# Linear layer plus factorization-machine interaction, with Strassen-style matrix products

A Trainium2 kernel in Tile, and a series of changes to it. Each change is traced through the code, then its result is given.

The kernel computes `x @ lin_w.T + lin_b` first and parks it in DRAM, then walks 22 column groups of the weight. For each group seven Strassen-type outer products are formed, each by `tree` (seven inner products) or, for indices in `HK` in the 24-wide groups, by `wide_tree` (twenty); their results are combined in `oa`, `ob` and `c`, squared and reduced over the embedding axis. Sums of squared weights collect in `w2_sum` for a last matmul with -0.5 times the squared input. All work but the load of `bias` is first recorded in `Plan`, where each op lists the atoms (column segments or PSUM banks) it reads and writes; `order` then places ops on engines, an op becoming eligible only once all its dependencies are placed. The instructions are emitted in that order, and the waits between engines are derived from it.

## The reference

~~~python
import numpy as np
import jax
import jax.numpy as jnp
def _softmax(x, axis=-1):
    return jax.nn.softmax(x, axis=axis)
def _gelu(x):
    return jax.nn.gelu(x, approximate=True)
def _silu(x):
    return jax.nn.silu(x)
def _sigmoid(x):
    return jax.nn.sigmoid(x)
def _layernorm(x, axis=-1, eps=1e-5):
    m = jnp.mean(x, axis=axis, keepdims=True)
    v = jnp.var(x, axis=axis, keepdims=True)
    return (x - m) / jnp.sqrt(v + eps)
def _scatter_add(tgt, idx, src, axis=0):
    return tgt.at[idx].add(src)
def _segment_sum(src, seg, n):
    return jax.ops.segment_sum(src, seg, n)
kernel_name = 'mk_rec_standalone_d1_rec_572006'
def setup_inputs(seed: int = 0):
    np.random.seed(seed)
    _w = jnp.asarray
    def _rec_inputs():
        import jax
        import jax.numpy as jnp
        _rk = jax.random.key(seed)
        r_x = -0.000520686 + 1.00062 * jax.random.normal(jax.random.fold_in(_rk, 1), (1024, 512), jnp.float32)
        return r_x
    r_x = _rec_inputs()
    def _L0_rec_setup():
        import jax, jax.numpy as jnp
        import numpy as np
        FEATURE_SIZE = 512
        MODEL_SIZE = 512
        EMBEDDING_SIZE = 64
        BATCH = 4096
        key = jax.random.key(seed)
        k_x, k_w, k_lw, k_lb = jax.random.split(key, 4)
        x = jax.random.normal(k_x, (BATCH, FEATURE_SIZE), dtype=jnp.float32)
        weight = jax.random.uniform(k_w, (EMBEDDING_SIZE, FEATURE_SIZE, MODEL_SIZE), dtype=jnp.float32)
        bound = 1.0 / np.sqrt(FEATURE_SIZE)
        lin_w = jax.random.uniform(k_lw, (MODEL_SIZE, FEATURE_SIZE), dtype=jnp.float32, minval=-bound, maxval=bound)
        lin_b = jax.random.uniform(k_lb, (MODEL_SIZE,), dtype=jnp.float32, minval=-bound, maxval=bound)
        return {'x': x, 'weight': weight, 'lin_w': lin_w, 'lin_b': lin_b}
    _L0_rec_all = _L0_rec_setup()
    _L0_rec_in = {k: v for k, v in _L0_rec_all.items() if k in ('weight', 'lin_w', 'lin_b', )}
    del _L0_rec_all
    return {
        "r_x": r_x,
        "L0_rec_weight": _L0_rec_in["weight"],
        "L0_rec_lin_w": _L0_rec_in["lin_w"],
        "L0_rec_lin_b": _L0_rec_in["lin_b"],
    }
def reference(r_x, L0_rec_weight, L0_rec_lin_w, L0_rec_lin_b):
    import jax
    import jax.numpy as jnp
    def _L0_rec_ref(x, weight, lin_w, lin_b):
        import jax, jax.numpy as jnp
        import numpy as np
        FEATURE_SIZE = 512
        MODEL_SIZE = 512
        EMBEDDING_SIZE = 64
        BATCH = 4096
        out_lin = x @ lin_w.T + lin_b
        xv = jnp.einsum('bf,efm->bem', x, weight)
        zp = jnp.einsum('bf,efm->bem', jnp.square(x), jnp.square(weight))
        interaction = 0.5 * jnp.sum(jnp.square(xv) - zp, axis=1)
        return out_lin + interaction
    y = _L0_rec_ref(r_x, L0_rec_weight, L0_rec_lin_w, L0_rec_lin_b)
    return y
~~~

## The kernel

This version passes the check below.

~~~python
import heapq
from collections import defaultdict
from contextlib import ExitStack
from types import SimpleNamespace
import concourse.bass as bass
import concourse.tile as tile
from concourse import mybir
from concourse.bass import ts
from concourse._compat import with_exitstack
F32 = mybir.dt.float32
AF = mybir.ActivationFunctionType
ALU = mybir.AluOpType
AX = mybir.AxisListType
P = 128
SEG = 128
ORDER = (1, 6, 2, 7, 4, 5, 3)
HK = ()
SLOT = {1: 0, 7: 1, 2: 2, 4: 3, 5: 4, 6: 5, 3: 6}
PLACE = {5: -6, 3: -2, 1: 0, 6: 3, 2: 4, 7: 6, 4: 9}
HSLOT = {
    19: 0, 11: 1, 12: 2, 17: 3, 2: 4, 0: 5, 10: 6, 14: 7, 7: 8, 4: 9, 16: 10, 9: 11,
    15: 12, 5: 13, 1: 14, 18: 15, 3: 16, 8: 17, 13: 18, 6: 19,
}
HSEQ = (17, 10, 0, 19, 7, 4, 6, 3, 14, 16, 9, 1, 18, 11, 12, 8, 2, 15, 5, 13)
HLEAD = 0
TBUF = 3
SPARE = 15.0
AHEAD = 20.0
PE, DVE, ACT, POOL, SP = "PE", "DVE", "ACT", "POOL", "SP"
def groups(n_m):
    return [16, 16] + [24] * ((n_m - 32) // 24)
class Plan:
    HOP = 0.18
    def __init__(self):
        self.ops = []
        self.writer = {}
        self.readers = defaultdict(list)
    def add(self, costs, emit, reads=(), writes=(), key=None, land=0.0, both=False):
        op = SimpleNamespace(
            n=len(self.ops), costs=costs, emit=emit, key=key, land=land,
            deps=set(), succ=[], latest=None, end=None, both=both,
        )
        for r in reads:
            if r in self.writer:
                op.deps.add(self.writer[r])
        for w in writes:
            op.deps.update(self.readers[w])
            if w in self.writer:
                op.deps.add(self.writer[w])
        for r in reads:
            self.readers[r].append(op.n)
        for w in writes:
            self.writer[w], self.readers[w] = op.n, []
        op.deps.discard(op.n)
        op.after = max((self.ops[d].after for d in op.deps), default=-1e9)
        if key is not None:
            op.key = op.after = max(key, op.after + 1e-6)
        self.ops.append(op)
    def order(self, spare=SPARE):
        ops = self.ops
        chain = sorted((o for o in ops if o.key is not None), key=lambda o: o.key)
        t = 0.0
        for o in chain:
            o.latest = t
            t += o.costs[PE]
        for o in reversed(ops):
            for d in o.deps:
                ops[d].succ.append(o.n)
            o.waits = [ops[d] for d in o.deps if o.key is None or ops[d].key is None]
        waiting = [len(o.succ) for o in ops]
        stack = [o for o in ops if not o.succ]
        while stack:
            o = stack.pop()
            latest = t if o.latest is None else o.latest
            cost = min(o.costs.values()) + o.land + self.HOP
            for x in o.succ:
                if o.key is None or ops[x].key is None:
                    latest = min(latest, ops[x].latest - cost)
            o.latest = latest
            for d in o.deps:
                waiting[d] -= 1
                if not waiting[d]:
                    stack.append(ops[d])
        left = [len(o.deps) for o in ops]
        pending = {e: set() for e in (PE, ACT, DVE, POOL, SP)}
        free = dict.fromkeys(pending, 0.0)
        running = dict.fromkeys(pending)
        times = [self.HOP]
        done, late = [], 0.0
        def release(o):
            for e in o.costs:
                pending[e].add(o.n)
        def ready(o):
            return max([0.0] + [d.end for d in o.waits]) + self.HOP
        def longer(e, by):
            free[e] += by
            running[e].end += by
            heapq.heappush(times, free[e])
            heapq.heappush(times, running[e].end + self.HOP)
        for o in ops:
            if not left[o.n]:
                release(o)
        def pick(e, now):
            if e == PE:
                able = [n for n in pending[e]
                        if ops[n].latest < now - late + AHEAD and ready(ops[n]) <= now + 1e-6]
                return ops[min(able, key=lambda n: ops[n].key)] if able else None
            at = {n: ready(ops[n]) for n in pending[e]}
            for n in sorted((n for n in at if at[n] <= now + 1e-6),
                            key=lambda n: (ops[n].latest, n)):
                o = ops[n]
                if len(o.costs) > 1 and e == DVE and o.latest + late - now > spare:
                    continue
                until = now + o.costs[e]
                if not any(
                    now + 1e-6 < at[u] < until - 0.2
                    and ops[u].latest < o.latest
                    and ops[u].latest + late < until + 0.1
                    for u in at
                ):
                    return o
            return None
        while len(done) < len(ops):
            now = heapq.heappop(times)
            moved = True
            while moved:
                moved = False
                for e in pending:
                    if free[e] > now + 1e-6:
                        continue
                    o = pick(e, now)
                    if o is None:
                        continue
                    moved = True
                    if e == PE:
                        late = max(late, now - o.latest)
                    cost = o.costs[e]
                    if e == DVE and o.both and free[POOL] > now + 0.1:
                        over = free[POOL] - now
                        cost += 0.9 * over
                        longer(POOL, 0.35 * over)
                    elif e == POOL and free[DVE] > now + 0.1 and running[DVE].both:
                        over = free[DVE] - now
                        cost += 0.5 * over
                        longer(DVE, 0.9 * over)
                    free[e] = now + cost
                    running[e] = o
                    o.end = free[e] + o.land
                    heapq.heappush(times, free[e])
                    heapq.heappush(times, o.end + self.HOP)
                    for f in o.costs:
                        pending[f].discard(o.n)
                    done.append((o, e))
                    for x in o.succ:
                        left[x] -= 1
                        if not left[x]:
                            release(ops[x])
        return done
class Reg:
    def __init__(self, tile, off, n, *outer):
        self.tile, self.off, self.n, self.outer = tile, off, n, outer
        self.size = n
        offs = [off]
        for step, count in outer:
            self.size *= count
            offs = [o + step * k for o in offs for k in range(count)]
        unit = tile.unit
        self.atoms = tuple(sorted({
            (tile.name, a) for o in offs for a in range(o // unit, (o + n - 1) // unit + 1)
        }))
    @property
    def ap(self):
        t = self.tile.ap
        free = [list(x) for x in self.outer] + [[1, self.n]]
        return bass.AP(tensor=t.tensor, offset=t.offset + self.off, ap=[list(t.ap[0])] + free)
@with_exitstack
def kernel_body(
    ctx: ExitStack,
    tc: tile.TileContext,
    xT: bass.AP,
    weight: bass.AP,
    lin_wT: bass.AP,
    lin_b: bass.AP,
    out: bass.AP,
):
    nc = tc.nc
    B = xT.shape[1]
    F = xT.shape[0]
    M = out.shape[1]
    E = weight.shape[0] // (F * M)
    NB, NK, KH, N = B // P, F // P, F // P // 2, 512
    H, Q = B // 2, B // 4
    GROUPS = groups(M)
    WIDE = max(GROUPS) // 2 * E
    V = WIDE // 3
    sb = ctx.enter_context(tc.tile_pool(name="sb", bufs=1))
    dram = ctx.enter_context(
        tc.tile_pool(name="dram", bufs=1, space=bass.MemoryType.DRAM)
    )
    ps = ctx.enter_context(
        tc.tile_pool(name="ps", bufs=1, space=bass.MemoryType.PSUM)
    )
    ctx.enter_context(tc.manual_schedule())
    buf = {}
    def make(name, size, pool=sb, unit=SEG):
        t = pool.tile([P, size], F32, tag=name, name=name)
        buf[name] = SimpleNamespace(name=name, ap=t[:, :], unit=unit, size=size, psum=pool is ps)
        return name
    def reg(name, off=0, n=None, *outer):
        t = buf[name]
        return Reg(t, off, t.size - off if n is None else n, *outer)
    def ring(names):
        state = [0]
        def take():
            state[0] += 1
            return names[(state[0] - 1) % len(names)]
        return take
    for i in range(1, 8):
        make(f"X{i}", 20 * P if i in HK else 7 * Q)
    for q in ("w11", "w12", "w21", "w22a", "w22b", "T1a", "T1b", "T2"):
        make(q, KH * WIDE)
    make("oa", 4 * WIDE)
    make("ob", 4 * WIDE)
    make("c", 4 * WIDE)
    t_ring = ring([make(f"t{k}", 12 * V) for k in range(TBUF)])
    p5_ring = ring([make(f"p5_{k}", WIDE) for k in range(2)])
    p53_ring = ring([make(f"p53_{k}", WIDE) for k in range(2)])
    wsq_ring = ring([make(f"wsq{k}", WIDE) for k in range(2)])
    for name in ("b1", "b3", "b2_0", "b2_1"):
        make(name, 2 * N, ps, N)
    b2_ring = ring(["b2_0", "b2_1"])
    acc_ring = ring([make(f"acc{k}", NB * max(GROUPS), sb, 4) for k in range(2)])
    make("w2_sum", NK * M, sb, 4)
    make("bias", M)
    acc_dram = dram.tile([P, NB, M], F32, tag="accd", name="accd")
    lin_dram = dram.tile([P, NB, M], F32, tag="lind", name="lind")
    plan = Plan()
    engines = {DVE: nc.vector, POOL: nc.gpsimd}
    MM = 0.0034 + 0.8550 / N
    def mm_cost(n):
        return 0.0034 + 2 * 0.42665 * n / N
    def tt(o, a, b, sub=False, only=None):
        psum = a.tile.psum or b.tile.psum
        costs = {DVE: 0.08 + 1.06 * o.size / 1024}
        if not psum:
            costs[POOL] = 0.14 + 2.19 * o.size / 1024
        def emit(e):
            f = engines[e].tensor_sub if sub else engines[e].tensor_add
            f(o.ap, a.ap, b.ap)
        plan.add({e: c for e, c in costs.items() if only in (None, e)}, emit,
                 a.atoms + b.atoms, o.atoms, both=not psum)
    def copy(o, i, negative=False):
        def emit(_):
            if negative:
                nc.scalar.activation(o.ap, i.ap, AF.Copy, scale=-1.0)
            else:
                nc.scalar.copy(o.ap, i.ap)
        plan.add({ACT: 0.19 + 0.00083 * o.size}, emit, i.atoms, o.atoms)
    def square(o, i):
        plan.add({ACT: 0.22 + 0.00083 * o.size},
                 lambda _: nc.scalar.activation(o.ap, i.ap, AF.Square), i.atoms, o.atoms)
    def reduce(o, i, writes):
        def emit(_):
            x = i.ap
            if len(x.shape) == 3:
                x = x.rearrange("p a (m e) -> p a m e", e=E)
            else:
                x = x.rearrange("p (m e) -> p m e", e=E)
            nc.vector.tensor_reduce(o, x, axis=AX.X, op=ALU.add)
        plan.add({DVE: 0.08 + 1.06 * i.size / 1024}, emit, i.atoms, writes)
    def dma(o, i, reads, writes, cost=2.4, land=1.5, queue=nc.sync):
        plan.add({SP: cost}, lambda _: queue.dma_start(o, i), reads, writes, land=land)
    def dma_add(o, i, rows, reads, writes):
        token = ("token", len(plan.ops))
        def emit(_):
            nc.gpsimd.dma_start(o, i, accum_op=ALU.add)
        cost = 2.9 * rows / 1024
        plan.add({POOL: 1.0}, emit, reads + writes, writes + (token,), land=cost + 2.5)
        plan.add({SP: cost}, None, (token,), ())
    def mm(o, x, w, start, key):
        plan.add(
            {PE: mm_cost(w.n) * len(o)},
            lambda _: [
                nc.tensor.matmul(a.ap, b.ap, w.ap, start=start, stop=True,
                                 skip_group_check=True)
                for a, b in zip(o, x)
            ],
            sum((r.atoms for r in (*x, w, *o)), ()), sum((r.atoms for r in o), ()), key=key,
        )
    x_src = xT.rearrange("(p k) b -> p k b", k=NK)
    lw_src = lin_wT.rearrange("(p k) m -> p k m", k=NK)
    nc.gpsimd.dma_start(reg("bias").ap, lin_b.partition_broadcast(P))
    def x_in(h, q, r=None):
        n = (h * 2 + q) * 2
        name, off = ("oa", n * H) if n < 6 else ("ob", (n - 6) * H)
        return reg(name, off, KH * H) if r is None else reg(name, off + r * H, H)
    for k in range(NK):
        q, r = divmod(k, KH)
        for h in range(2):
            o = x_in(h, q, r)
            dma(o.ap, x_src[:, k, ts(h, H)], (), o.atoms, 1.2, 2.0,
                nc.sync if h == 0 else nc.scalar)
        o = reg("ob", KH * H + k * M, M)
        dma(o.ap, lw_src[:, k, :], (), o.atoms, 1.2, 2.0)
    lin_banks = ["b1", "b3", "b2_0", "b2_1"]
    for k in range(NK):
        q, r = divmod(k, KH)
        for g, bank in enumerate(lin_banks):
            x = x_in(g // 2, q, r)
            w = reg("ob", KH * H + k * M, M)
            def emit(_, k=k, g=g, bank=bank, x=x, w=w):
                for j in range(2):
                    nc.tensor.matmul(
                        reg(bank, j * N, N).ap, x.ap[:, ts((g * 2 + j) % (NB // 2), P)], w.ap,
                        start=(k == 0), stop=(k == NK - 1),
                    )
            plan.add({PE: 2 * mm_cost(N)}, emit, x.atoms + w.atoms, reg(bank).atoms,
                     key=-1000 + 4 * k + g)
    for g, bank in enumerate(lin_banks):
        name, off = ("c", g * 2 * M) if g < 3 else ("w22b", 0)
        for j in range(2):
            tt(reg(name, off + j * M, M), reg(bank, j * N, N), reg("bias"))
        o = reg(name, off, 2 * M)
        dma(lin_dram[:, ts(g, 2), :].rearrange("p a m -> p (a m)"), o.ap, o.atoms, (("lin", g),))
    def x_block(i):
        return reg(f"X{i}", 0, 4 * Q)
    for i, a in ((1, (0, 0)), (2, (0, 1)), (4, (1, 1))):
        copy(x_block(i), x_in(*a))
    def minus_both(o, a, b):
        plan.add(
            {DVE: 0.08 + 1.06 * o.size / 1024},
            lambda _: nc.vector.scalar_tensor_tensor(
                o.ap, a.ap, -1.0, b.ap, ALU.mult, ALU.subtract
            ),
            a.atoms + b.atoms, o.atoms, both=True,
        )
    tt(x_block(5), x_in(1, 1), x_in(1, 0), True)
    minus_both(x_block(6), x_block(5), x_in(0, 0))
    tt(x_block(7), x_in(0, 0), x_in(1, 0), True)
    minus_both(x_block(3), x_in(0, 1), x_block(6))
    for i in ORDER:
        a11, a21, a12, a22, s1, s2, s4 = (reg(f"X{i}", s * Q, Q) for s in range(7))
        for o, a, b, sub in ((s1, a21, a22, 0), (s2, s1, a11, 1), (s4, a12, s2, 1), (a21, a11, a21, 1)):
            tt(o, a, b, sub)
    def widen(i):
        def x(slot, *outer):
            return reg(f"X{i}", slot * P, P, *outer)
        def pair(slot):
            return x(slot, (P, 2))
        def both(slot):
            return x(slot, (0, 2))
        tt(pair(2), pair(0), pair(2), True)
        tt(pair(8), both(3), pair(5), True)
        tt(pair(10), pair(1), both(3), True)
        tt(pair(12), pair(5), pair(1), True)
        tt(pair(14), both(7), pair(5), True)
        tt(x(7), x(7), x(3), True)
        minus_both(x(16), x(0), x(5))
        tt(x(17), x(4), x(5))
        tt(x(18), x(0), x(4), True)
        tt(x(19), x(0), x(6), True)
        tt(x(4), x(6), x(4), True)
        tt(x(1), x(0), x(1))
        tt(x(2), x(2), x(0), True)
    QUAD = ("w11", "w12", "w21", "w22")
    def w(g, q):
        return q + "ab"[g % 2] if q in ("w22", "T1") else q
    base = [0]
    for mg in GROUPS:
        base.append(base[-1] + mg)
    def source(g, q):
        iw = GROUPS[g] // 2 * E
        lo = base[g] * F * E + q * P * KH * iw
        return weight[lo:lo + P * KH * iw].rearrange("(p x) -> p x", p=P)
    def load(g, names):
        iw = GROUPS[g] // 2 * E
        for name, q in names:
            for k in range(KH):
                o = reg(name, k * iw, iw)
                dma(o.ap, source(g, q)[:, k * iw:(k + 1) * iw], (), o.atoms, 2.4 * iw / 1024)
    def outer_sum(g, which):
        o, i = {
            1: (w(g, "T1"), None), 2: ("T2", w(g, "T1")), 3: ("w12", w(g, "w22")), 4: ("w21", "T2"),
        }[which]
        n = KH * GROUPS[g] // 2 * E
        o = reg(o, 0, n)
        if i is None:
            dma_add(o.ap, source(g, 0), n, (), o.atoms)
        else:
            dma_add(o.ap, reg(i, 0, n).ap, n, reg(i, 0, n).atoms, o.atoms)
    def w_squares(g, q):
        row, col = divmod(QUAD.index(q), 2)
        mi = GROUPS[g] // 2
        for k in range(KH):
            i, sq = reg(w(g, q), k * mi * E, mi * E), reg(wsq_ring(), 0, mi * E)
            square(sq, i)
            o = reg("w2_sum", (row * KH + k) * M + base[g] + col * mi, mi)
            reduce(o.ap, sq, o.atoms)
    def finish(g, i, r, row, m):
        half, col = {2: (0, 0), 3: (0, 1), 4: (1, 0), 5: (1, 1)}[i]
        mg = GROUPS[g]
        n = r.n // E
        o = reg(acc_name[g], (half * 4 + row) * mg + col * mg // 2 + m, n,
                *(((mg, r.outer[0][1]),) if r.outer else ()))
        square(r, r)
        reduce(o.ap, r, o.atoms)
    ADDEND = {6: "oa", 2: "oa", 7: "ob", 4: "oa", 3: "ob"}
    TARGET = {1: "oa", 6: "ob", 2: "oa", 7: "oa", 3: "ob", 4: "c"}
    RHS = {1: "w11", 2: "w21", 3: "w22", 4: "w21", 5: "T1", 6: "T2", 7: "w12"}
    acc_name = {}
    def tree(time, g, i):
        iw = GROUPS[g] // 2 * E
        n = iw // 2
        r = w(g, RHS[i])
        b11, b12, b21, b22 = (reg(r, k * iw + c * n, n) for k in range(KH) for c in range(2))
        tn = t_ring()
        t = {k: reg(tn, (k - 1) * n, n) for k in range(1, 5)}
        for o, a, b in ((t[1], b12, b11), (t[2], b22, t[1]), (t[3], b22, b12), (t[4], b21, t[2])):
            tt(o, a, b, True, POOL)
        rhs = {1: b11, 2: b21, 3: b22, 4: t[4], 5: t[1], 6: t[2], 7: t[3]}
        pair = 2 * mm_cost(n)
        def product(p, bank, first):
            mm([reg(bank, j * N, n) for j in range(2)],
               [reg(f"X{i}", SLOT[p] * Q + j * P, P) for j in range(2)],
               rhs[p], first, time + PLACE[p] * pair)
        def whole(bank):
            return reg(bank, 0, n, (N, 2))
        def part(name, pos):
            q, cc = divmod(pos, 2)
            return reg(name, 2 * q * WIDE + cc * n, n, (WIDE, 2))
        def small(name):
            return reg(name, 0, n, (n, 2))
        def end(name, pos):
            q, cc = divmod(pos, 2)
            finish(g, i, part(name, pos), 2 * q, cc * n // E)
        def outer_psum(bank, pos):
            if i == 1:
                copy(part("oa", pos), whole(bank))
            elif i == 5:
                for o in ("oa", "ob"):
                    tt(part(o, pos), part(o, pos), whole(bank))
                end("oa", pos)
            else:
                tt(part(TARGET[i], pos), whole(bank), part(ADDEND[i], pos))
                if i in (2, 4, 3):
                    end(TARGET[i], pos)
        def outer_sbuf(bank, p, pos):
            if i == 1:
                tt(part("oa", pos), whole(bank), small(p))
            elif i == 5:
                tt(small(p), whole(bank), small(p))
                for o in ("oa", "ob"):
                    tt(part(o, pos), part(o, pos), small(p))
                end("oa", pos)
            else:
                a, o = part(ADDEND[i], pos), part(TARGET[i], pos)
                z = small(p) if TARGET[i] == ADDEND[i] else o
                tt(z, whole(bank), small(p))
                tt(o, z, a)
                if i in (2, 4, 3):
                    end(TARGET[i], pos)
        b2, p5, p53 = b2_ring(), p5_ring(), p53_ring()
        product(5, "b3", True)
        copy(small(p5), whole("b3"))
        product(3, "b3", False)
        copy(small(p53), whole("b3"))
        product(1, "b1", True)
        copy(whole(b2), whole("b1"))
        product(6, b2, False)
        outer_sbuf(b2, p53, 1)
        product(2, "b1", False)
        outer_psum("b1", 0)
        product(7, b2, False)
        outer_sbuf(b2, p5, 3)
        product(4, b2, False)
        outer_psum(b2, 2)
        return 14 * mm_cost(n)
    def wide_tree(time, g, i, fresh_bank):
        iw = GROUPS[g] // 2 * E
        r = w(g, RHS[i])
        def bk(k, c):
            return reg(r, k * iw + (2 - c) * V, V)
        def cols(k):
            return reg(r, k * iw, V, (2 * V, 2))
        def twice(x):
            return Reg(x.tile, x.off, x.n, (0, 2))
        tn = t_ring()
        def t(k, count=1):
            return reg(tn, k * V, V, *(((V, 2),) if count == 2 else ()))
        sums = (
            (t(9), bk(0, 1), bk(1, 1), 0),
            (t(0, 2), cols(0), twice(bk(0, 1)), 1),
            (t(2, 2), t(0, 2), twice(bk(1, 1)), 1),
            (t(4, 2), t(2, 2), cols(1), 0),
            (t(11), bk(1, 0), bk(1, 2), 0),
            (t(8), t(11), bk(1, 1), 1),
            (t(6, 2), t(0, 2), twice(t(8)), 0),
            (t(10), t(6), bk(0, 0), 0),
        )
        for o, a, b, sub in sums:
            tt(o, a, b, sub, POOL)
        rhs = {
            0: t(4), 10: t(5), 17: t(9), 19: t(10), 7: t(2), 16: bk(0, 2), 15: t(0),
            1: bk(1, 2), 4: t(3), 9: bk(0, 0), 5: t(1), 18: bk(1, 0), 14: bk(1, 1),
            3: t(6), 8: bk(1, 0), 13: t(8), 6: t(7), 2: bk(1, 2), 11: bk(0, 0), 12: bk(0, 2),
        }
        fresh, main = fresh_bank, b2_ring()
        aux = "b2_1" if main == "b2_0" else "b2_0"
        bank = {"T": (fresh, 0), "U": (fresh, 1), "Q": (main, 0), "S": (main, 1),
                "R": (aux, 0), "V": (aux, 1)}
        cost = mm_cost(V)
        def h(b, half=None):
            name, k = bank[b]
            return reg(name, k * N, 2 * V) if half is None else reg(name, k * N + half * V, V)
        def product(p, b, half, first=False):
            mm([h(b, half)], [reg(f"X{i}", HSLOT[p] * P, P)], rhs[p], first,
               time + (HSEQ.index(p) - HLEAD) * cost)
        def cell(name, m, c):
            return reg(name, m * WIDE + (2 - c) * V, V)
        def cells(name, m, c, m2, c2):
            x, y = cell(name, m, c), cell(name, m2, c2)
            return reg(name, x.off, V, (y.off - x.off, 2))
        pn, qn = p5_ring(), p53_ring()
        pp, p19, n5 = reg(pn, 0, 2 * V), reg(pn, 2 * V, V), reg(qn, 0, V)
        if i == 5:
            outs = (("oa", "oa"), ("ob", "ob"))
        else:
            outs = ((TARGET[i], ADDEND.get(i)),)
        def leave(b, half, at, extra=None, sub=False, extra_sub=False):
            x = h(b, half)
            for o, a in outs:
                f = cell if len(at) == 2 else cells
                d = f(o, *at)
                if a is None:
                    if extra is not None:
                        tt(d, x, extra, extra_sub)
                    else:
                        copy(d, x, sub)
                elif extra is None:
                    tt(d, f(a, *at), x, sub)
                else:
                    tt(d, f(a, *at), extra, extra_sub)
                    tt(d, d, x, sub)
        product(17, "U", 0, True)
        copy(Reg(h("Q").tile, h("Q").off, V, (V, 2)), twice(h("U", 0)))
        product(10, "T", 1, True)
        product(0, "T", 0)
        copy(h("S"), h("T"))
        copy(pp, h("T"))
        product(19, "U", 1)
        copy(p19, h("U", 1))
        product(7, "Q", 0)
        product(4, "Q", 1)
        copy(h("R"), h("Q"))
        product(6, "S", 1)
        product(3, "S", 0)
        tt(h("S", 1), h("S", 1), p19, True)
        copy(h("V"), h("S"), True)
        product(14, "U", 0)
        leave("U", 0, (3, 1))
        product(16, "Q", 0)
        product(9, "Q", 1)
        leave("Q", None, (1, 2, 2, 0), pp)
        product(1, "R", 0)
        product(18, "R", 1)
        leave("R", None, (3, 2, 3, 0), pp)
        product(11, "V", 0)
        product(12, "V", 1)
        if ADDEND.get(i) is None and i != 5:
            leave("V", 0, (1, 0), p19, extra_sub=True)
            leave("V", 1, (2, 2))
        else:
            for o, a in outs:
                at = (1, 0, 2, 2)
                if o == a:
                    tt(cell(o, 1, 0), cell(o, 1, 0), p19, True)
                tt(cells(o, *at), cells(a, *at), h("V"))
                if o != a:
                    tt(cell(o, 1, 0), cell(o, 1, 0), p19, True)
        product(8, "S", 0)
        product(2, "S", 1)
        copy(n5, h("S", 1))
        leave("S", 0, (0, 0), p19)
        leave("S", 1, (0, 2), sub=True)
        product(15, "Q", 0)
        product(5, "Q", 1)
        leave("Q", None, (1, 1, 2, 1))
        product(13, "S", 0)
        leave("S", 0, (0, 1), n5, extra_sub=True)
        if i in (2, 4, 5, 3):
            for m in (3, 1, 2, 0):
                finish(g, i, reg(outs[0][0], m * WIDE, iw), m, 0)
        return 20 * cost
    time, fresh = 0.0, "b1"
    for g, mg in enumerate(GROUPS):
        acc_name[g] = acc_ring()
        load(g, (("w11", 0), ("w12", 1), (w(g, "T1"), 1), ("T2", 3)))
        outer_sum(g, 1)
        outer_sum(g, 2)
        load(g, ((w(g, "w22"), 3), ("w21", 2)))
        w_squares(g, "w12")
        for i in ORDER:
            if i == 1:
                w_squares(g, "w11")
            if i == 2:
                w_squares(g, "w21")
            if i == 7:
                outer_sum(g, 3)
            if i == 4:
                outer_sum(g, 4)
            if i == 5:
                w_squares(g, "w22")
            hk = i in HK and mg == max(GROUPS)
            if hk and GROUPS[g - 1] != mg:
                widen(i)
            if hk:
                fresh = "b1" if fresh == "b3" else "b3"
                time += wide_tree(time, g, i, fresh)
            else:
                fresh = "b1"
                time += tree(time, g, i)
        if g + 1 < len(GROUPS):
            o = reg(acc_name[g], 0, NB * mg)
            dma(acc_dram[:, :, base[g]:base[g + 1]], o.ap.rearrange("p (b m) -> p b m", b=NB),
                o.atoms, (("accd", g),), 1.0)
    last = len(GROUPS) - 1
    edge, mg = base[last], GROUPS[last]
    def area(name):
        return reg(name, 0, 2 * N)
    xe = {(0, 0): area("w11"), (0, 1): area("X1"), (1, 0): area("T2"), (1, 1): area("X6")}
    acc_all = [area(n) for n in (w(last + 1, "w22"), "X2", "w12", "X7")]
    lin_all = [area(n) for n in ("w21", "X4", w(last, "T1"), "X5")]
    def view(r, lo=0, hi=M):
        return r.ap.rearrange("p (a m) -> p a m", a=2)[:, :, lo:hi]
    for (h, q), x in xe.items():
        dma(view(x), x_src[:, ts(q, KH), ts(h, H)], (), x.atoms)
        plan.add(
            {DVE: 1.24},
            lambda _, x=x: nc.vector.scalar_tensor_tensor(
                x.ap, x.ap, -0.5, x.ap, ALU.mult, ALU.mult
            ),
            x.atoms, x.atoms,
        )
    for g in range(4):
        dma(view(acc_all[g], 0, edge), acc_dram[:, ts(g, 2), 0:edge],
            tuple(("accd", k) for k in range(last)), acc_all[g].atoms)
        dma(view(lin_all[g]), lin_dram[:, ts(g, 2), :], (("lin", g),), lin_all[g].atoms)
    def add_acc(g, lo, hi, a, reads):
        r = lin_all[g]
        plan.add(
            {DVE: 0.15 + 1.09 * 2 * (hi - lo) / 1024},
            lambda _: nc.vector.scalar_tensor_tensor(
                view(r, lo, hi), a, 0.5, view(r, lo, hi), ALU.mult, ALU.add
            ),
            reads + r.atoms, r.atoms,
        )
    for g in range(4):
        add_acc(g, 0, edge, view(acc_all[g], 0, edge), acc_all[g].atoms)
    for g in range(4):
        r = reg(acc_name[last], g * 2 * mg, 2 * mg)
        add_acc(g, edge, M, r.ap.rearrange("p (a m) -> p a m", a=2), r.atoms)
    out_dst = out.rearrange("(n p) m -> p n m", p=P)
    for g, bank in enumerate(("b3", "b1", "b2_0", "b2_1")):
        h = g // 2
        for j in range(2):
            def emit(_, bank=bank, g=g, h=h, j=j):
                for k in range(NK):
                    nc.tensor.matmul(
                        reg(bank, j * N, N).ap,
                        view(xe[h, k // KH])[:, k % KH, ts((g * 2 + j) % (NB // 2), P)],
                        reg("w2_sum", k * M, M).ap,
                        start=(k == 0), stop=(k == NK - 1),
                    )
            plan.add({PE: 4 * mm_cost(N)}, emit,
                     xe[h, 0].atoms + xe[h, 1].atoms + reg("w2_sum").atoms,
                     reg(bank, j * N, N).atoms, key=1e6 + 2 * g + j)
            o = Reg(acc_all[g].tile, j * M, M)
            tt(o, reg(bank, j * N, N), Reg(lin_all[g].tile, j * M, M))
            dma(out_dst[:, g * 2 + j, :], o.ap, o.atoms, ())
    for op, engine in plan.order():
        if op.emit:
            op.emit(engine)
def kernel(r_x, L0_rec_weight, L0_rec_lin_w, L0_rec_lin_b):
    import numpy as np
    import concourse.bacc as bacc
    from concourse.bass_utils import run_bass_kernel_spmd
    w = np.asarray(L0_rec_weight)
    n_e, n_f, n_m = w.shape
    p, n_k = 128, n_f // 128
    parts, m0 = [], 0
    for mg in groups(n_m):
        part = w[:, :, m0:m0 + mg].reshape(n_e, p, 2, n_k // 2, 2, mg // 2)
        parts.append(part.transpose(2, 4, 1, 3, 5, 0).reshape(-1))
        m0 += mg
    arrays = {
        "xT": np.ascontiguousarray(np.asarray(r_x).T),
        "weight": np.concatenate(parts),
        "lin_wT": np.ascontiguousarray(np.asarray(L0_rec_lin_w).T),
        "lin_b": np.ascontiguousarray(L0_rec_lin_b),
    }
    nc = bacc.Bacc("TRN2", target_bir_lowering=False, num_devices=1)
    args = [
        nc.dram_tensor(n, a.shape, F32, kind="ExternalInput").ap()
        for n, a in arrays.items()
    ]
    shape = (arrays["xT"].shape[1], arrays["lin_wT"].shape[1])
    args.append(nc.dram_tensor("out", shape, F32, kind="ExternalOutput").ap())
    with tile.TileContext(nc) as tc:
        kernel_body(tc, *args)
    r = run_bass_kernel_spmd(nc, [arrays], core_ids=[0])
    return r.results[0]["out"]
~~~

## The check

Each version is built for the chip and then run in the instruction-level simulator with its race detector on. The run must end, and the outputs must be finite and agree with the reference within bounds. A version can fail by a data race (a PSUM bank conflict among them), a semaphore race, a deadlock, NaN or inf, wrong values, a read of memory that it has not written, or a refusal by the build. The simulator fills memory that was never written with NaN and refuses most reads of bytes that still belong to an earlier tile. Tile gives a tile its slot at its first write; tiles of one tag take their slots in the order in which the code first writes them, while other ready work may be reordered; a deadlock over slots is found when the kernel is built.

## Change 1, to the kernel above

~~~diff
--- before.py
+++ after.py
@@ -14,7 +14,7 @@
 P = 128
 SEG = 128
 ORDER = (1, 6, 2, 7, 4, 5, 3)
-HK = ()
+HK = (1, 6, 2, 7, 4, 3)
 SLOT = {1: 0, 7: 1, 2: 2, 4: 3, 5: 4, 6: 5, 3: 6}
 PLACE = {5: -6, 3: -2, 1: 0, 6: 3, 2: 4, 7: 6, 4: 9}
 HSLOT = {
~~~

The change sets `HK` to six of the seven indices, so those `X{i}` buffers grow to 20 * P columns and the 24-wide groups run `wide_tree` for them, the first of these groups after `widen`. Two things are to be checked: whether all tiles of pool `sb` together fit in a partition's usable SBUF, and whether every `start=False` product in `wide_tree` finds its PSUM columns' written-bits in the state it needs.

An F32 `X{i}` of 20 * P = 2560 columns takes 10 KiB per partition and one of 7 * Q = 1792 takes 7, so six large and one small take 67 KiB. Eight weight tiles of KH * WIDE = 1536 columns take 48, `oa`, `ob` and `c` 36, three `t{k}` of 12 * V = 3072 columns 36. The `p5_`, `p53_` and `wsq` pairs add 18, the two `acc` tiles 1.5, `w2_sum` 8, `bias` 2. With `bufs=1` and a tag per name nothing is shared: 216.5 KiB. The Trainium skill's page "SBUF — State Buffer" leaves about 208 usable on trn2.

The linear matmuls write all 512 columns in every half of `b2_0` and `b2_1`, and no `start=True` returns there before the output stage. The Trainium skill's page "PSUM — Partial Sum Buffer" states that scalar-engine writes leave the bits alone, so products add onto the copies. In the fresh banks 17 and 10 clear, then 19 and 0 overwrite. The bits are right, but pool `sb` does not fit and the kernel cannot be built.

Verdict: the build refuses it.

Result: the version was refused by the build.

~~~text
ValueError: Not enough space for pool "sb" with 216.5 kb per partition, max_allocated=0 in MemoryType.SB. There was 207.8740234375 kb per partition left
  Pool allocated at kernel.py:196
  line 709, in kernel: kernel_body(tc, *args)
~~~

## Change 2, to the kernel above

~~~diff
--- before.py
+++ after.py
@@ -14,7 +14,7 @@
 P = 128
 SEG = 128
 ORDER = (1, 6, 2, 7, 4, 5, 3)
-HK = ()
+HK = (1, 6, 2, 7, 4, 3)
 SLOT = {1: 0, 7: 1, 2: 2, 4: 3, 5: 4, 6: 5, 3: 6}
 PLACE = {5: -6, 3: -2, 1: 0, 6: 3, 2: 4, 7: 6, 4: 9}
 HSLOT = {
@@ -22,9 +22,7 @@
     15: 12, 5: 13, 1: 14, 18: 15, 3: 16, 8: 17, 13: 18, 6: 19,
 }
 HSEQ = (17, 10, 0, 19, 7, 4, 6, 3, 14, 16, 9, 1, 18, 11, 12, 8, 2, 15, 5, 13)
-HLEAD = 0
-TBUF = 3
-SPARE = 15.0
+HLEAD = 3
 AHEAD = 20.0
 PE, DVE, ACT, POOL, SP = "PE", "DVE", "ACT", "POOL", "SP"
 def groups(n_m):
@@ -56,7 +54,7 @@
         if key is not None:
             op.key = op.after = max(key, op.after + 1e-6)
         self.ops.append(op)
-    def order(self, spare=SPARE):
+    def order(self, spare=4.0):
         ops = self.ops
         chain = sorted((o for o in ops if o.key is not None), key=lambda o: o.key)
         t = 0.0
@@ -74,8 +72,7 @@
             latest = t if o.latest is None else o.latest
             cost = min(o.costs.values()) + o.land + self.HOP
             for x in o.succ:
-                if o.key is None or ops[x].key is None:
-                    latest = min(latest, ops[x].latest - cost)
+                latest = min(latest, ops[x].latest - cost)
             o.latest = latest
             for d in o.deps:
                 waiting[d] -= 1
@@ -86,12 +83,12 @@
         free = dict.fromkeys(pending, 0.0)
         running = dict.fromkeys(pending)
         times = [self.HOP]
-        done, late = [], 0.0
+        done, late, nxt = [], 0.0, 0
         def release(o):
             for e in o.costs:
                 pending[e].add(o.n)
         def ready(o):
-            return max([0.0] + [d.end for d in o.waits]) + self.HOP
+            return max([0.0] + [ops[d].end for d in o.deps]) + self.HOP
         def longer(e, by):
             free[e] += by
             running[e].end += by
@@ -217,12 +214,12 @@
         return take
     for i in range(1, 8):
         make(f"X{i}", 20 * P if i in HK else 7 * Q)
-    for q in ("w11", "w12", "w21", "w22a", "w22b", "T1a", "T1b", "T2"):
+    for q in ("w11", "w12", "w21", "w22a", "w22b", "T1", "T2"):
         make(q, KH * WIDE)
     make("oa", 4 * WIDE)
     make("ob", 4 * WIDE)
     make("c", 4 * WIDE)
-    t_ring = ring([make(f"t{k}", 12 * V) for k in range(TBUF)])
+    t_ring = ring([make(f"t{k}", 12 * V) for k in range(2)])
     p5_ring = ring([make(f"p5_{k}", WIDE) for k in range(2)])
     p53_ring = ring([make(f"p53_{k}", WIDE) for k in range(2)])
     wsq_ring = ring([make(f"wsq{k}", WIDE) for k in range(2)])
@@ -364,7 +361,7 @@
         tt(x(2), x(2), x(0), True)
     QUAD = ("w11", "w12", "w21", "w22")
     def w(g, q):
-        return q + "ab"[g % 2] if q in ("w22", "T1") else q
+        return q + "ab"[g % 2] if q == "w22" else q
     base = [0]
     for mg in GROUPS:
         base.append(base[-1] + mg)
@@ -380,7 +377,7 @@
                 dma(o.ap, source(g, q)[:, k * iw:(k + 1) * iw], (), o.atoms, 2.4 * iw / 1024)
     def outer_sum(g, which):
         o, i = {
-            1: (w(g, "T1"), None), 2: ("T2", w(g, "T1")), 3: ("w12", w(g, "w22")), 4: ("w21", "T2"),
+            1: ("T1", None), 2: ("T2", "T1"), 3: ("w12", w(g, "w22")), 4: ("w21", "T2"),
         }[which]
         n = KH * GROUPS[g] // 2 * E
         o = reg(o, 0, n)
@@ -594,7 +591,7 @@
     time, fresh = 0.0, "b1"
     for g, mg in enumerate(GROUPS):
         acc_name[g] = acc_ring()
-        load(g, (("w11", 0), ("w12", 1), (w(g, "T1"), 1), ("T2", 3)))
+        load(g, (("w11", 0), ("w12", 1), ("T1", 1), ("T2", 3)))
         outer_sum(g, 1)
         outer_sum(g, 2)
         load(g, ((w(g, "w22"), 3), ("w21", 2)))
@@ -629,7 +626,7 @@
         return reg(name, 0, 2 * N)
     xe = {(0, 0): area("w11"), (0, 1): area("X1"), (1, 0): area("T2"), (1, 1): area("X6")}
     acc_all = [area(n) for n in (w(last + 1, "w22"), "X2", "w12", "X7")]
-    lin_all = [area(n) for n in ("w21", "X4", w(last, "T1"), "X5")]
+    lin_all = [area(n) for n in ("w21", "X4", "T1", "X5")]
     def view(r, lo=0, hi=M):
         return r.ap.rearrange("p (a m) -> p a m", a=2)[:, :, lo:hi]
     for (h, q), x in xe.items():
~~~

The change fills `HK` with six indices, merges `T1a` and `T1b` into `T1`, cuts the `t` ring to two, and alters `HLEAD` and the timing in `order`. Two things are to be checked: whether the `sb` tiles, with six larger `X{i}`, fit in a partition's usable SBUF, and whether each group's load of `T1` is ordered after the previous group's last read of it.

Six `X{i}` of 20 * P = 2560 F32 columns take 10 KiB per partition each and `X5` takes 7, together 67. Seven weight tiles of KH * WIDE = 1536 columns take 42, `oa`, `ob` and `c` 36, two `t{k}` of 12 * V = 3072 columns 24. The `p5_`, `p53_` and `wsq` pairs add 18, the two `acc` tiles 1.5, `w2_sum` 8 and `bias` 2. The sum is 198.5 KiB, under the 208 that remain of 224 after 16 of DMA scratch.

`T1` is read by `outer_sum(g, 2)` and, since 5 is not in `HK`, by the POOL subtractions and products 1, 2 and 3 of `tree`. `plan.add` appends each of them to `self.readers` of every 128-column atom it touches. The next group's load names those atoms as writes, so `op.deps.update(self.readers[w])` collects them all. `left` keeps the load out of `pending` until they are in `done`. It is emitted behind them, and the derived waits follow that order; the altered times only choose among released ops. `wide_tree`, which now runs, is exact: with a_r and b_r the two feature parts of row block r, and u_c and v_c those of weight block c, cell (3, 1) is products 17 and 14, a_3(u_1 + v_1) + (b_3 - a_3)v_1 = a_3 u_1 + b_3 v_1, and the other eleven cells reduce in the same way.

Verdict: it passes the check.

Result: the version passed the check.

## Change 3, on top of change 2

~~~diff
--- before.py
+++ after.py
@@ -72,7 +72,8 @@
             latest = t if o.latest is None else o.latest
             cost = min(o.costs.values()) + o.land + self.HOP
             for x in o.succ:
-                latest = min(latest, ops[x].latest - cost)
+                if o.key is None or ops[x].key is None:
+                    latest = min(latest, ops[x].latest - cost)
             o.latest = latest
             for d in o.deps:
                 waiting[d] -= 1
@@ -83,12 +84,12 @@
         free = dict.fromkeys(pending, 0.0)
         running = dict.fromkeys(pending)
         times = [self.HOP]
-        done, late, nxt = [], 0.0, 0
+        done, late = [], 0.0
         def release(o):
             for e in o.costs:
                 pending[e].add(o.n)
         def ready(o):
-            return max([0.0] + [ops[d].end for d in o.deps]) + self.HOP
+            return max([0.0] + [d.end for d in o.waits]) + self.HOP
         def longer(e, by):
             free[e] += by
             running[e].end += by
@@ -271,9 +272,8 @@
         token = ("token", len(plan.ops))
         def emit(_):
             nc.gpsimd.dma_start(o, i, accum_op=ALU.add)
-        cost = 2.9 * rows / 1024
-        plan.add({POOL: 1.0}, emit, reads + writes, writes + (token,), land=cost + 2.5)
-        plan.add({SP: cost}, None, (token,), ())
+        plan.add({POOL: 1.0}, emit, reads, (token,))
+        plan.add({SP: 2.9 * rows / 1024}, None, reads + (token,) + writes, writes, land=2.5)
     def mm(o, x, w, start, key):
         plan.add(
             {PE: mm_cost(w.n) * len(o)},
~~~

The change drops matmul-to-matmul dependencies from the timing in `order`, and in `dma_add` moves the destination's atoms from the POOL op to the SP op that emits nothing. Two things are to be checked: whether each accumulating DMA is emitted after its destination's load and earlier readers, and whether matmuls sharing a PSUM bank are still emitted in dependency order.

`outer_sum(g, 1)` passes `()` as reads, so the POOL op whose `emit` issues `nc.gpsimd.dma_start(o, i, accum_op=ALU.add)` now names only a fresh `token`. Its `deps` is empty and its `left` is 0, in all 22 groups. At the first time, `self.HOP`, nothing is released for PE, ACT or DVE; POOL picks one of these ops, and SP, which holds the loads, comes last in `pending`. The first entry of `done` therefore accumulates into `T1` ahead of every load of `T1`. The SP op that now carries the atoms does wait for the load, but its `emit` is None.

The Trainium skill's page "DMA: Bandwidth & Descriptors" states that an accumulate reads its destination and writes it later. Nothing has written `T1`, so that read meets unwritten memory. On a chip the load emitted afterwards would also erase the sum.

For matmuls, `left` still counts every entry of `deps`, and `waits` alters times only, so products on one bank stay in order. The kernel breaks at `T1` regardless.

Verdict: it reads memory that it has not written, or goes out of bounds.

Result: the version read memory that it had not written, or went out of bounds.

~~~text
RuntimeError: Attempt to read data for sbuf tensor T1_77 (id: 18) accessed memory that's uninitialized
~~~

## Change 4, on top of change 2

This one passes the check and is taken as given; later changes start from it.

~~~diff
--- before.py
+++ after.py
@@ -22,7 +22,9 @@
     15: 12, 5: 13, 1: 14, 18: 15, 3: 16, 8: 17, 13: 18, 6: 19,
 }
 HSEQ = (17, 10, 0, 19, 7, 4, 6, 3, 14, 16, 9, 1, 18, 11, 12, 8, 2, 15, 5, 13)
-HLEAD = 3
+HLEAD = 0
+TBUF = 3
+SPARE = 15.0
 AHEAD = 20.0
 PE, DVE, ACT, POOL, SP = "PE", "DVE", "ACT", "POOL", "SP"
 def groups(n_m):
@@ -72,7 +74,8 @@
             latest = t if o.latest is None else o.latest
             cost = min(o.costs.values()) + o.land + self.HOP
             for x in o.succ:
-                latest = min(latest, ops[x].latest - cost)
+                if o.key is None or ops[x].key is None:
+                    latest = min(latest, ops[x].latest - cost)
             o.latest = latest
             for d in o.deps:
                 waiting[d] -= 1
@@ -83,12 +86,12 @@
         free = dict.fromkeys(pending, 0.0)
         running = dict.fromkeys(pending)
         times = [self.HOP]
-        done, late, nxt = [], 0.0, 0
+        done, late = [], 0.0
         def release(o):
             for e in o.costs:
                 pending[e].add(o.n)
         def ready(o):
-            return max([0.0] + [ops[d].end for d in o.deps]) + self.HOP
+            return max([0.0] + [d.end for d in o.waits]) + self.HOP
         def longer(e, by):
             free[e] += by
             running[e].end += by
~~~

## Change 5, on top of change 4

~~~diff
--- before.py
+++ after.py
@@ -222,7 +222,7 @@
     make("oa", 4 * WIDE)
     make("ob", 4 * WIDE)
     make("c", 4 * WIDE)
-    t_ring = ring([make(f"t{k}", 12 * V) for k in range(2)])
+    t_ring = ring([make(f"t{k}", 12 * V) for k in range(TBUF)])
     p5_ring = ring([make(f"p5_{k}", WIDE) for k in range(2)])
     p53_ring = ring([make(f"p53_{k}", WIDE) for k in range(2)])
     wsq_ring = ring([make(f"wsq{k}", WIDE) for k in range(2)])
@@ -274,9 +274,8 @@
         token = ("token", len(plan.ops))
         def emit(_):
             nc.gpsimd.dma_start(o, i, accum_op=ALU.add)
-        cost = 2.9 * rows / 1024
-        plan.add({POOL: 1.0}, emit, reads + writes, writes + (token,), land=cost + 2.5)
-        plan.add({SP: cost}, None, (token,), ())
+        plan.add({POOL: 1.0}, emit, reads, (token,))
+        plan.add({SP: 2.9 * rows / 1024}, None, reads + (token,) + writes, writes, land=2.5)
     def mm(o, x, w, start, key):
         plan.add(
             {PE: mm_cost(w.n) * len(o)},
@@ -594,7 +593,7 @@
     time, fresh = 0.0, "b1"
     for g, mg in enumerate(GROUPS):
         acc_name[g] = acc_ring()
-        load(g, (("w11", 0), ("w12", 1), ("T1", 1), ("T2", 3)))
+        load(g, (("w11", 0), ("w12", 1), (w(g, "T1"), 1), ("T2", 3)))
         outer_sum(g, 1)
         outer_sum(g, 2)
         load(g, ((w(g, "w22"), 3), ("w21", 2)))
@@ -629,7 +628,7 @@
         return reg(name, 0, 2 * N)
     xe = {(0, 0): area("w11"), (0, 1): area("X1"), (1, 0): area("T2"), (1, 1): area("X6")}
     acc_all = [area(n) for n in (w(last + 1, "w22"), "X2", "w12", "X7")]
-    lin_all = [area(n) for n in ("w21", "X4", "T1", "X5")]
+    lin_all = [area(n) for n in ("w21", "X4", w(last, "T1"), "X5")]
     def view(r, lo=0, hi=M):
         return r.ap.rearrange("p (a m) -> p a m", a=2)[:, :, lo:hi]
     for (h, q), x in xe.items():
~~~

The change sizes the `t` ring by `TBUF`, names `T1` through `w`, and in `dma_add` moves the destination's atoms from the POOL op to the SP op that emits nothing. Two things are to be checked: whether the `sb` tiles with three `t` buffers fit in a partition's usable SBUF, and whether each accumulating DMA is emitted after its destination's load and earlier readers.

`TBUF` is 3, so `t0` to `t2` of 12 * V = 3072 F32 columns take 36 KiB per partition. Six `X{i}` of 2560 columns and `X5` of 1792 take 67, seven weight tiles of 1536 columns 42, `oa`, `ob` and `c` 36. The `p5_`, `p53_` and `wsq` pairs add 18, the two `acc` tiles 1.5, `w2_sum` 8 and `bias` 2. `w` gives a letter only to `w22`, so `w(g, "T1")` is still `T1` and the renaming changes no tile. The sum is 210.5 KiB; of 224 per partition, 16 go to DMA scratch and 208 remain. Pool `sb` is about 2.5 KiB too large.

In `dma_add` the POOL op that issues the DMA no longer names the destination. For `outer_sum(g, 1)` its reads are `()`, so `deps` is empty and the accumulate into `T1` is emitted ahead of the load of `T1`. That is a second fault, a read of unwritten memory, but it shows only when instructions run. Space for the pool is settled while the kernel is built, so the build stops first.

Verdict: the build refuses it.

Result: the version was refused by the build.

~~~text
ValueError: Not enough space for pool "sb" with 210.5 kb per partition, max_allocated=0 in MemoryType.SB. There was 207.8740234375 kb per partition left
  Pool allocated at kernel.py:196
  line 708, in kernel: kernel_body(tc, *args)
~~~
